# Two attention layers and two gated channel-mix layers on a residual

A Trainium2 kernel in raw Bass, and a series of changes to it. Each change is traced through the code, then its result is given.

The kernel keeps a residual of 8 batches by 512 tokens by 128 features in `X` and runs four phases over it: latent attention, channel mix, rotary causal attention, channel mix. Each phase loops over the 8 batches; the attention phases loop inside over 16 heads and 4 query tiles. VectorE does the normalisation, copies, masks and residual adds, GpSimd the reciprocal square root, ScalarE the exponential and tanh, and TensorE the matmuls and transposes into eight named PSUM banks. Nothing is scheduled automatically: every dependence between engines, and the dependences VectorE has on its own results, is ordered by semaphores, most of which rise by one per batch, head or tile and are awaited at a computed count. One DMA loads `X`, and one DMA stores it after 32 increments of `x_done`.

## The inputs

The reference program's inputs, by name, type and shape:

~~~text
L0_attn_a_x: float32 [8, 512, 128]
L0_attn_a_Wq: float32 [128, 128]
L0_attn_a_Wk: float32 [128, 128]
L0_attn_a_Wv: float32 [128, 128]
L0_attn_a_Wo: float32 [128, 128]
L0_attn_a_W_down_kv: float32 [128, 32]
L0_attn_a_W_up_k: float32 [32, 128]
L0_attn_a_W_up_v: float32 [32, 128]
L0_attn_b_wq: float32 [128, 128]
L0_attn_b_wk: float32 [128, 8]
L0_attn_b_wv: float32 [128, 8]
L0_attn_b_wo: float32 [128, 128]
L0_ffn_W_r: float32 [128, 128]
L0_ffn_W_k: float32 [128, 128]
L0_ffn_W_v: float32 [128, 128]
L0_ffn_mu_r: float32 [128]
L0_ffn_mu_k: float32 [128]
~~~

## The kernel

This version passes the check below.

~~~python
import numpy as np
import concourse.bass as bass
import concourse.mybir as mybir
from contextlib import ExitStack
F32 = mybir.dt.float32
ALU = mybir.AluOpType
ACT = mybir.ActivationFunctionType
AX = mybir.AxisListType
P = 128
B, S = 8, 512
TILES = S // P
H, HD = 16, 8
LAT = 32
CLAMP = 10000.0
EPS = 1e-5
SCALE_A = float(np.float32(1.0) / (np.sqrt(np.float32(P)) + np.float32(1e-8)))
SCALE_B = float(np.float32(1.0) / np.float32(np.sqrt(HD)))
WEIGHTS = ["wq_a", "wk_a", "wv_a", "wo_a", "w_down", "w_up_k", "w_up_v", "wq_b", "wq_b_swapped",
           "wk_b", "wk_b_swapped", "wv_b", "wo_b", "w_r", "w_k", "w_v", "mu_r", "mu_k"]
TABLES = ["identity", "head_mask", "decay", "causal", "rope_cos", "rope_sin"]
def build(nc, dram, out):
    with ExitStack() as ctx:
        def sb(name, shape, dt=F32):
            return ctx.enter_context(nc.sbuf_tensor(name, shape, dt))
        def bank(name):
            return ctx.enter_context(nc.psum_tensor(name, [P, 512], F32))
        def sem(name):
            return ctx.enter_context(nc.semaphore(name))
        X = sb("residual", [P, B, TILES, P])
        w = {n: sb(n + "_sb", list(dram[n].shape)) for n in WEIGHTS + TABLES}
        w_sum = sb("w_sum", [P, P])
        w_sum_t = sb("w_sum_t", [P, P])
        w_lat_t = sb("w_lat_t", [LAT, P])
        w_kk = sb("w_kk", [P, P])
        w_vv = sb("w_vv", [P, P])
        mu_rest = sb("mu_rest", [P, 2])
        half = sb("minus_half", [P, TILES])
        eps = sb("eps", [P, TILES])
        stats = sb("stats", [P, TILES, 6])
        moments = sb("moments", [P, TILES, 2])
        var_eps = sb("var_eps", [P, TILES])
        rstd = sb("rstd", [P, TILES])
        normed = sb("normed", [P, TILES, P])
        xt = sb("xt", [P, 1 + S])
        q_t = sb("q_t", [P, S])
        k_t = sb("k_t", [P, S])
        rot = sb("rot", [P, S])
        v_sb = sb("v_sb", [P, TILES, P])
        q_head = sb("q_head", [P, S])
        w1 = sb("w1", [P, S])
        w2 = sb("w2", [P, S])
        row_max = sb("row_max", [P, 1])
        neg_max = sb("neg_max", [P, 1])
        probs = sb("probs", [P, S])
        probs_t = sb("probs_t", [P, TILES, P])
        row_sum = sb("row_sum", [P, 1])
        row_inv = sb("row_inv", [P, 1])
        o_sb = sb("o_sb", [P, TILES, P])
        o_t = sb("o_t", [P, S])
        mix_r = sb("mix_r", [P, S])
        mix_k = sb("mix_k", [P, S])
        part_r = sb("part_r", [P, S])
        part_k = sb("part_k", [P, S])
        relu_k = sb("relu_k", [P, S])
        act_k = sb("act_k", [P, S])
        gate = sb("gate", [P, S])
        gated = sb("gated", [P, S])
        ps_t, ps_q, ps_k, ps_v, ps_q2, ps_k2, ps_s, ps_o = [
            bank("ps_" + n) for n in ("t", "q", "k", "v", "q2", "k2", "s", "o")]
        loaded = sem("loaded")
        x_loaded = sem("x_loaded")
        names = ("const_ready zeroed w_summed w_sum_tr w_sum_copied lat_done lat_copied kv_folded kv_copied "
                 "stats_done moments_done var_done rstd_done normed_done xt_done xt_copied "
                 "proj_done rot_step proj_copied head_picked scores_done w_step weighted max_done "
                 "exp_done pt_done pt_copied sum_step o_done o_scaled ot_done ot_copied wo_done "
                 "x_done mix_step mixed k_done relu_done k_acted ffn_done gate_done gated_done stored")
        s = {n: sem(n) for n in names.split()}
        block = ctx.enter_context(nc.Block())
        N_LOADS = len(WEIGHTS) + len(TABLES)
        PHASES = ["a", "ffn", "b", "ffn"]
        ATT = {0: 0, 2: 1}
        FFN = {1: 0, 3: 1}
        @block.sync
        def _(sp):
            for t in WEIGHTS + TABLES:
                sp.dma_start(w[t][:], dram[t]).then_inc(loaded, 16)
            sp.dma_start(X[:], dram["x"].rearrange("b (t p) d -> p b t d", p=P)).then_inc(x_loaded, 16)
            sp.wait_ge(s["x_done"], 4 * B)
            sp.dma_start(out.rearrange("b (t p) d -> p b t d", p=P), X[:]).then_inc(s["stored"], 16)
            sp.wait_ge(s["stored"], 16)
        @block.gpsimd
        def _(pool):
            pool.memset(eps[:], EPS)
            pool.memset(half[:], -0.5).then_inc(s["const_ready"], 1)
            pool.wait_ge(s["const_ready"], 1)
            for phase in range(4):
                with pool.Fori(0, B) as b:
                    n = b + (phase * B + 1)
                    pool.wait_ge(s["moments_done"], n)
                    pool.tensor_tensor(var_eps[:], moments[:, :, 1], eps[:], ALU.add).then_inc(s["var_done"], 1)
                    pool.wait_ge(s["var_done"], n)
                    pool.tensor_tensor(rstd[:], var_eps[:], half[:], ALU.pow).then_inc(s["rstd_done"], 1)
        @block.scalar
        def _(act):
            for phase in range(4):
                with act.Fori(0, B) as b:
                    if phase in ATT:
                        with act.Fori(0, H) as h:
                            for qt in range(TILES):
                                m = ((ATT[phase] * B + b) * H + h) * TILES + (qt + 1)
                                act.wait_ge(s["max_done"], m)
                                act.activation(probs[:], w2[:], ACT.Exp, bias=neg_max[:]).then_inc(s["exp_done"], 1)
                    else:
                        act.wait_ge(s["ffn_done"], b + (FFN[phase] * B + 1))
                        act.activation(gate[:], ps_q[:], ACT.Tanh, scale=0.5).then_inc(s["gate_done"], 1)
        @block.tensor
        def _(pe):
            ident = w["identity"]
            pe.wait_ge(loaded, 16 * N_LOADS)
            pe.wait_ge(s["w_summed"], 1)
            pe.transpose(ps_t[:, 0:P], w_sum[:], ident[:]).then_inc(s["w_sum_tr"], 1)
            pe.wait_ge(s["w_sum_copied"], 1)
            pe.matmul(ps_q[0:LAT, 0:P], w["w_down"][:], w_sum_t[:], start=True, stop=True).then_inc(s["lat_done"], 1)
            pe.wait_ge(s["lat_copied"], 1)
            pe.matmul(ps_k[:, 0:P], w_lat_t[:], w["w_up_k"][:], start=True, stop=True)
            pe.matmul(ps_v[:, 0:P], w_lat_t[:], w["w_up_v"][:], start=True, stop=True).then_inc(s["kv_folded"], 1)
            pe.wait_ge(s["kv_copied"], 1)
            def transposed(n):
                pe.wait_ge(s["normed_done"], n)
                for t in range(TILES):
                    last = pe.transpose(ps_t[:, t * P:(t + 1) * P], normed[:, t, :], ident[:])
                last.then_inc(s["xt_done"], 1)
            for phase in range(4):
                with pe.Fori(0, B) as b:
                    n = b + (phase * B + 1)
                    transposed(n)
                    if phase in ATT:
                        a = ATT[phase]
                        na = b + (a * B + 1)
                        pe.wait_ge(s["xt_copied"], n)
                        xs = xt[:, 1:1 + S]
                        wq, wk = (w["wq_a"], w_kk) if a == 0 else (w["wq_b"], w["wk_b"])
                        wv, nv = (w_vv, P) if a == 0 else (w["wv_b"], HD)
                        pe.matmul(ps_q[:], wq[:], xs, start=True, stop=True)
                        pe.matmul(ps_k[:], wk[:], xs, start=True, stop=True)
                        if a:
                            pe.matmul(ps_q2[:], w["wq_b_swapped"][:], xs, start=True, stop=True)
                            pe.matmul(ps_k2[:], w["wk_b_swapped"][:], xs, start=True, stop=True)
                        for t in range(TILES):
                            last = pe.matmul(ps_v[:, t * P:t * P + nv], xt[:, 1 + t * P:1 + (t + 1) * P], wv[:],
                                             start=True, stop=True)
                        last.then_inc(s["proj_done"], 1)
                        with pe.Fori(0, H) as h:
                            pe.wait_ge(s["proj_copied"], na)
                            pe.wait_ge(s["head_picked"], (a * B + b) * H + h + 1)
                            for qt in range(TILES):
                                m = ((a * B + b) * H + h) * TILES + (qt + 1)
                                pe.matmul(ps_s[:], q_head[:, qt * P:(qt + 1) * P], k_t[:], start=True, stop=True)\
                                  .then_inc(s["scores_done"], 1)
                                pe.wait_ge(s["exp_done"], m)
                                for t in range(TILES):
                                    last = pe.transpose(ps_t[:, t * P:(t + 1) * P], probs[:, t * P:(t + 1) * P], ident[:])
                                last.then_inc(s["pt_done"], 1)
                                pe.wait_ge(s["pt_copied"], m)
                                for t in range(TILES):
                                    v = v_sb[:, t, bass.ds(h * HD, HD)] if a == 0 else v_sb[:, t, 0:HD]
                                    last = pe.matmul(ps_o[:, 0:HD], probs_t[:, t, :], v,
                                                     start=(t == 0), stop=(t == TILES - 1))
                                last.then_inc(s["o_done"], 1)
                                pe.wait_ge(s["o_scaled"], m)
                        for t in range(TILES):
                            last = pe.transpose(ps_t[:, t * P:(t + 1) * P], o_sb[:, t, :], ident[:])
                        last.then_inc(s["ot_done"], 1)
                        pe.wait_ge(s["ot_copied"], na)
                        wo = w["wo_a"] if a == 0 else w["wo_b"]
                        for t in range(TILES):
                            last = pe.matmul(ps_v[:, t * P:(t + 1) * P], o_t[:, t * P:(t + 1) * P], wo[:],
                                             start=True, stop=True)
                        last.then_inc(s["wo_done"], 1)
                    else:
                        nf = b + (FFN[phase] * B + 1)
                        pe.wait_ge(s["mixed"], nf)
                        pe.matmul(ps_k[:], w["w_k"][:], mix_k[:], start=True, stop=True).then_inc(s["k_done"], 1)
                        for t in range(TILES):
                            pe.matmul(ps_q[:, t * P:(t + 1) * P], mix_r[:, t * P:(t + 1) * P], w["w_r"][:],
                                      start=True, stop=True)
                        pe.wait_ge(s["k_acted"], nf)
                        for t in range(TILES):
                            last = pe.matmul(ps_v[:, t * P:(t + 1) * P], act_k[:, t * P:(t + 1) * P], w["w_v"][:],
                                             start=True, stop=True)
                        last.then_inc(s["ffn_done"], 1)
        @block.vector
        def _(dve):
            dve.memset(xt[:, 0:1], 0.0).then_inc(s["zeroed"], 1)
            dve.memset(v_sb[:], 0.0).then_inc(s["zeroed"], 1)
            dve.wait_ge(loaded, 16 * N_LOADS)
            dve.tensor_tensor(w_sum[:], w["wk_a"][:], w["wv_a"][:], ALU.add).then_inc(s["w_summed"], 1)
            for i, mu in enumerate(("mu_r", "mu_k")):
                dve.tensor_scalar(mu_rest[:, i:i + 1], w[mu][:], -1.0, 1.0, ALU.mult, ALU.add).then_inc(s["zeroed"], 1)
            dve.wait_ge(s["w_sum_tr"], 1)
            dve.tensor_copy(w_sum_t[:], ps_t[:, 0:P]).then_inc(s["w_sum_copied"], 1)
            dve.wait_ge(s["lat_done"], 1)
            dve.tensor_copy(w_lat_t[:], ps_q[0:LAT, 0:P]).then_inc(s["lat_copied"], 1)
            dve.wait_ge(s["kv_folded"], 1)
            dve.tensor_copy(w_kk[:], ps_k[:, 0:P])
            dve.tensor_copy(w_vv[:], ps_v[:, 0:P]).then_inc(s["kv_copied"], 1)
            dve.wait_ge(s["zeroed"], 4)
            dve.wait_ge(s["kv_copied"], 1)
            dve.wait_ge(x_loaded, 16)
            for phase in range(4):
                with dve.Fori(0, B) as b:
                    n = b + (phase * B + 1)
                    if phase:
                        dve.wait_ge(s["x_done"], n - B)
                    for t in range(TILES):
                        last = dve.bn_stats(stats[:, t, :], X[:, b, t, :])
                    last.then_inc(s["stats_done"], 1)
                    dve.wait_ge(s["stats_done"], n)
                    n = dve.snap(b + (phase * B + 1))
                    for t in range(TILES):
                        last = dve.bn_aggr(moments[:, t, :], stats[:, t, :])
                    last.then_inc(s["moments_done"], 1)
                    dve.wait_ge(s["rstd_done"], n)
                    for t in range(TILES):
                        last = dve.tensor_scalar(normed[:, t, :], X[:, b, t, :], moments[:, t, 0:1], rstd[:, t:t + 1],
                                                 ALU.subtract, ALU.mult)
                    last.then_inc(s["normed_done"], 1)
                    dve.wait_ge(s["xt_done"], n)
                    dve.tensor_copy(xt[:, 1:1 + S], ps_t[:]).then_inc(s["xt_copied"], 1)
                    if phase in ATT:
                        a = ATT[phase]
                        na = b + (a * B + 1)
                        dve.wait_ge(s["proj_done"], na)
                        if a == 0:
                            dve.tensor_copy(q_t[:], ps_q[:])
                            dve.tensor_copy(k_t[:], ps_k[:])
                            dve.tensor_copy(v_sb[:].rearrange("p t d -> p (t d)"), ps_v[:]).then_inc(s["proj_copied"], 1)
                        else:
                            c, sn = w["rope_cos"], w["rope_sin"]
                            k0 = b * 4
                            dve.tensor_tensor(q_t[:], ps_q[:], c[:], ALU.mult)
                            dve.tensor_tensor(rot[:], ps_q2[:], sn[:], ALU.mult).then_inc(s["rot_step"], 1)
                            dve.wait_ge(s["rot_step"], k0 + 1)
                            dve.tensor_tensor(q_t[:], q_t[:], rot[:], ALU.add).then_inc(s["rot_step"], 1)
                            dve.wait_ge(s["rot_step"], k0 + 2)
                            dve.tensor_tensor(k_t[:], ps_k[:], c[:], ALU.mult)
                            dve.tensor_tensor(rot[:], ps_k2[:], sn[:], ALU.mult).then_inc(s["rot_step"], 1)
                            dve.wait_ge(s["rot_step"], k0 + 3)
                            dve.tensor_tensor(k_t[:], k_t[:], rot[:], ALU.add).then_inc(s["rot_step"], 1)
                            dve.tensor_copy(v_sb[:, :, 0:HD], ps_v[:].rearrange("p (t d) -> p t d", d=P)[:, :, 0:HD])\
                               .then_inc(s["proj_copied"], 1)
                        with dve.Fori(0, H) as h:
                            dve.wait_ge(s["proj_copied"], na)
                            mh = (a * B + b) * H + h
                            dve.tensor_scalar(q_head[:], q_t[:], w["head_mask"][:, bass.ds(h, 1)], None, ALU.mult)\
                               .then_inc(s["head_picked"], 1)
                            for qt in range(TILES):
                                m = mh * TILES + (qt + 1)
                                dve.wait_ge(s["scores_done"], m)
                                if a == 0:
                                    dve.tensor_scalar(w1[:], ps_s[:], SCALE_A, -CLAMP, ALU.mult, ALU.max)\
                                       .then_inc(s["w_step"], 1)
                                    dve.wait_ge(s["w_step"], m)
                                    dve.scalar_tensor_tensor(w2[:], w1[:], CLAMP, w["decay"][:, qt, :], ALU.min, ALU.mult)\
                                       .then_inc(s["weighted"], 1)
                                else:
                                    dve.scalar_tensor_tensor(w2[:], ps_s[:], SCALE_B, w["causal"][:, qt, :],
                                                             ALU.mult, ALU.min).then_inc(s["weighted"], 1)
                                dve.wait_ge(s["weighted"], m)
                                dve.reduce_max(row_max[:], w2[:], AX.X).then_inc(s["sum_step"], 1)
                                dve.wait_ge(s["sum_step"], m * 3 - 2)
                                dve.tensor_scalar(neg_max[:], row_max[:], -1.0, None, ALU.mult).then_inc(s["max_done"], 1)
                                dve.wait_ge(s["exp_done"], m)
                                dve.reduce_sum(row_sum[:], probs[:], AX.X).then_inc(s["sum_step"], 1)
                                dve.wait_ge(s["sum_step"], m * 3 - 1)
                                dve.reciprocal(row_inv[:], row_sum[:]).then_inc(s["sum_step"], 1)
                                dve.wait_ge(s["pt_done"], m)
                                dve.tensor_copy(probs_t[:].rearrange("p t d -> p (t d)"), ps_t[:]).then_inc(s["pt_copied"], 1)
                                dve.wait_ge(s["o_done"], m)
                                dve.wait_ge(s["sum_step"], m * 3)
                                dve.tensor_scalar(o_sb[:, qt, bass.ds(h * HD, HD)], ps_o[:, 0:HD], row_inv[:], None,
                                                  ALU.mult).then_inc(s["o_scaled"], 1)
                        dve.wait_ge(s["ot_done"], na)
                        dve.tensor_copy(o_t[:], ps_t[:]).then_inc(s["ot_copied"], 1)
                        dve.wait_ge(s["wo_done"], na)
                        dve.tensor_tensor(X[:, b, :, :].rearrange("p t d -> p (t d)"), ps_v[:],
                                          X[:, b, :, :].rearrange("p t d -> p (t d)"), ALU.add).then_inc(s["x_done"], 1)
                    else:
                        nf = b + (FFN[phase] * B + 1)
                        dve.wait_ge(s["xt_copied"], n)
                        dve.tensor_scalar(part_r[:], xt[:, 0:S], mu_rest[:, 0:1], None, ALU.mult)
                        dve.tensor_scalar(part_k[:], xt[:, 0:S], mu_rest[:, 1:2], None, ALU.mult).then_inc(s["mix_step"], 1)
                        dve.wait_ge(s["mix_step"], nf)
                        dve.scalar_tensor_tensor(mix_r[:], xt[:, 1:1 + S], w["mu_r"][:], part_r[:], ALU.mult, ALU.add)
                        dve.scalar_tensor_tensor(mix_k[:], xt[:, 1:1 + S], w["mu_k"][:], part_k[:], ALU.mult, ALU.add)\
                           .then_inc(s["mixed"], 1)
                        dve.wait_ge(s["k_done"], nf)
                        dve.tensor_scalar(relu_k[:], ps_k[:], 0.0, None, ALU.max).then_inc(s["relu_done"], 1)
                        dve.wait_ge(s["relu_done"], nf)
                        dve.tensor_tensor(act_k[:], relu_k[:], relu_k[:], ALU.mult).then_inc(s["k_acted"], 1)
                        dve.wait_ge(s["gate_done"], nf)
                        dve.scalar_tensor_tensor(gated[:], gate[:], 1.0, ps_v[:], ALU.add, ALU.mult)\
                           .then_inc(s["gated_done"], 1)
                        dve.wait_ge(s["gated_done"], nf)
                        xb = X[:, b, :, :].rearrange("p t d -> p (t d)")
                        dve.scalar_tensor_tensor(xb, gated[:], 0.5, xb, ALU.mult, ALU.add).then_inc(s["x_done"], 1)
def tables():
    i = np.arange(S, dtype=np.float32)
    dist = np.abs(i[:, None] - i[None, :])
    decay = np.exp(np.float32(-0.01 * 0.01) * dist).astype(np.float32)
    causal = np.where(i[:, None] >= i[None, :], np.float32(3.0e38), np.float32(-3.0e38)).astype(np.float32)
    freqs = (np.float32(1.0) / np.float32(1000.0) ** (np.arange(0, HD, 2, dtype=np.float32) / np.float32(HD)))
    ang = i[None, :] * freqs[:, None].astype(np.float32)
    cos, sin = np.cos(ang), np.sin(ang)
    rows = np.arange(P)
    by_tile = lambda m: np.ascontiguousarray(m.reshape(TILES, P, S).transpose(1, 0, 2))
    return {
        "identity": np.eye(P, dtype=np.float32),
        "head_mask": (rows[:, None] // HD == np.arange(H)[None, :]).astype(np.float32),
        "decay": by_tile(decay),
        "causal": by_tile(causal),
        "rope_cos": np.tile(np.concatenate([cos, cos]), (H, 1)).astype(np.float32),
        "rope_sin": np.tile(np.concatenate([-sin, sin]), (H, 1)).astype(np.float32),
    }
def kernel(**inputs):
    import concourse.bacc as bacc
    from concourse.bass_utils import run_bass_kernel_spmd
    x = {k.removeprefix("L0_"): np.ascontiguousarray(v) for k, v in inputs.items()}
    split = np.array([*range(0, HD, 2), *range(1, HD, 2)])
    swap = np.array([*range(1, HD, 2), *range(0, HD, 2)])
    heads = (np.arange(H) * HD)[:, None]
    wq_b = x["attn_b_wq"].T
    wk_b = x["attn_b_wk"]
    arrays = {
        "x": x["attn_a_x"], "wq_a": x["attn_a_Wq"], "wk_a": x["attn_a_Wk"], "wv_a": x["attn_a_Wv"],
        "wo_a": x["attn_a_Wo"], "w_down": x["attn_a_W_down_kv"], "w_up_k": x["attn_a_W_up_k"],
        "w_up_v": x["attn_a_W_up_v"],
        "wq_b": wq_b[:, (heads + split).ravel()], "wq_b_swapped": wq_b[:, (heads + swap).ravel()],
        "wk_b": np.tile(wk_b[:, split], (1, H)), "wk_b_swapped": np.tile(wk_b[:, swap], (1, H)),
        "wv_b": x["attn_b_wv"], "wo_b": x["attn_b_wo"].T,
        "w_r": x["ffn_W_r"].T, "w_k": x["ffn_W_k"].T, "w_v": x["ffn_W_v"].T,
        "mu_r": x["ffn_mu_r"].reshape(P, 1), "mu_k": x["ffn_mu_k"].reshape(P, 1),
        **tables(),
    }
    arrays = {k: np.ascontiguousarray(v) for k, v in arrays.items()}
    nc = bacc.Bacc("TRN2", target_bir_lowering=False, num_devices=1)
    dram = {k: nc.dram_tensor(k + "_dram", v.shape, mybir.dt.from_np(v.dtype), kind="ExternalInput").ap()
            for k, v in arrays.items()}
    out = nc.dram_tensor("out_0_dram", (B, S, P), F32, kind="ExternalOutput").ap()
    build(nc, dram, out)
    result = run_bass_kernel_spmd(nc, [{k + "_dram": v for k, v in arrays.items()}], core_ids=[0])
    return result.results[0]["out_0_dram"]
~~~

## The check

Each version is built for the chip and then run in the instruction-level simulator with its race detector on. The run must end, and the outputs must be finite and agree with the reference within bounds. A version can fail by a data race (a PSUM bank conflict among them), a semaphore race, a deadlock, NaN or inf, wrong values, a read of memory that it has not written, or a refusal by the build. The simulator fills memory that was never written with NaN and refuses most reads of bytes that still belong to an earlier tile.

## Change 1, to the kernel above

~~~diff
--- before.py
+++ after.py
@@ -90,7 +90,6 @@
             sp.wait_ge(s["stored"], 16)
         @block.gpsimd
         def _(pool):
-            pool.memset(eps[:], EPS)
             pool.memset(half[:], -0.5).then_inc(s["const_ready"], 1)
             pool.wait_ge(s["const_ready"], 1)
             for phase in range(4):
~~~

The change removes the GpSimd `memset` that fills `eps` with `EPS`, leaving the `memset` of `half` and the wait on `const_ready`. Two things are to be checked: whether the wait on `const_ready` still orders the write of `half` before the `pow` that reads it, and whether every buffer read by the `tensor_tensor` that produces `var_eps` has been written before that read.

`const_ready` has one increment, attached to `pool.memset(half[:], -0.5)`, and the next line is `pool.wait_ge(s["const_ready"], 1)`. No other engine increments that semaphore, so a value of 1 means that the 128 x 4 values of `half` are written. The `pow` stands in the loop behind that wait, and its read of `half` is ordered.

`eps` is still allocated by `eps = sb("eps", [P, TILES])`. The deleted `memset` was its only writer: the DMA loads fill the 24 tensors of `WEIGHTS + TABLES` and `X`, and no VectorE, ScalarE or TensorE line names `eps`. The reader remains: `pool.tensor_tensor(var_eps[:], moments[:, :, 1], eps[:], ALU.add)`.

In phase 0 with `b` = 0 that instruction waits for `moments_done` at 1, which VectorE gives after four `bn_aggr` instructions that need nothing from GpSimd. The wait passes, and the first `tensor_tensor` reads all 512 values of `eps` unwritten. On a chip, whatever bytes lie there would be added to the variance.

Verdict: it reads memory that it has not written, or goes out of bounds.

Result: the version read memory that it had not written, or went out of bounds.

~~~text
RuntimeError: Attempt to read data for sbuf tensor eps (id: 38) accessed memory that's uninitialized
~~~

## Change 2, to the kernel above

~~~diff
--- before.py
+++ after.py
@@ -216,7 +216,6 @@
                         last = dve.bn_stats(stats[:, t, :], X[:, b, t, :])
                     last.then_inc(s["stats_done"], 1)
                     dve.wait_ge(s["stats_done"], n)
-                    n = dve.snap(b + (phase * B + 1))
                     for t in range(TILES):
                         last = dve.bn_aggr(moments[:, t, :], stats[:, t, :])
                     last.then_inc(s["moments_done"], 1)
@@ -249,8 +248,8 @@
                             dve.tensor_tensor(k_t[:], k_t[:], rot[:], ALU.add).then_inc(s["rot_step"], 1)
                             dve.tensor_copy(v_sb[:, :, 0:HD], ps_v[:].rearrange("p (t d) -> p t d", d=P)[:, :, 0:HD])\
                                .then_inc(s["proj_copied"], 1)
+                        dve.wait_ge(s["proj_copied"], na)
                         with dve.Fori(0, H) as h:
-                            dve.wait_ge(s["proj_copied"], na)
                             mh = (a * B + b) * H + h
                             dve.tensor_scalar(q_head[:], q_t[:], w["head_mask"][:, bass.ds(h, 1)], None, ALU.mult)\
                                .then_inc(s["head_picked"], 1)
~~~

The change deletes the `snap` that recomputes `n` on VectorE and moves VectorE's `proj_copied` wait from inside the head loop to just before it. Two things are to be checked: whether the first `n` still gives the right value at every later wait in the iteration, and whether one `proj_copied` wait orders the writes of `q_t` before every head's read of it.

The first `n` is `b + (phase * B + 1)`, and the deleted line assigns the same formula. Between the two stand only `bn_stats` instructions and waits, and nothing in the body alters `b`. `n` is used afterwards for `rstd_done`, `xt_done` and, in the channel-mix phases, `xt_copied`. Each of these rises once per iteration, through 1 to 32 over four phases of 8 batches, so the thresholds match the counts. GpSimd and TensorE use the same expression without `snap`.

In phase 0 `q_t` is copied first, then `k_t`, then `v_sb`, and the last copy increments `proj_copied`. In phase 2 the rotary add into `q_t` is itself awaited through `rot_step` at `k0 + 2`. The Trainium skill's VectorE page says that its pipeline drain does not make a read after a write on the same engine safe, so a wait is needed. The wait at `na` stands ahead of all 16 heads. The head loop only reads `q_t`; its next write follows a later `proj_done`. One passed wait therefore orders every `q_head` multiplication.

Verdict: it passes the check.

Result: the version passed the check.

## Change 3, to the kernel above

~~~diff
--- before.py
+++ after.py
@@ -97,7 +97,7 @@
                 with pool.Fori(0, B) as b:
                     n = b + (phase * B + 1)
                     pool.wait_ge(s["moments_done"], n)
-                    pool.tensor_tensor(var_eps[:], moments[:, :, 1], eps[:], ALU.add).then_inc(s["var_done"], 1)
+                    pool.tensor_scalar(var_eps[:], moments[:, :, 1], EPS, None, ALU.add).then_inc(s["var_done"], 1)
                     pool.wait_ge(s["var_done"], n)
                     pool.tensor_tensor(rstd[:], var_eps[:], half[:], ALU.pow).then_inc(s["rstd_done"], 1)
         @block.scalar
@@ -150,8 +150,8 @@
                             last = pe.matmul(ps_v[:, t * P:t * P + nv], xt[:, 1 + t * P:1 + (t + 1) * P], wv[:],
                                              start=True, stop=True)
                         last.then_inc(s["proj_done"], 1)
+                        pe.wait_ge(s["proj_copied"], na)
                         with pe.Fori(0, H) as h:
-                            pe.wait_ge(s["proj_copied"], na)
                             pe.wait_ge(s["head_picked"], (a * B + b) * H + h + 1)
                             for qt in range(TILES):
                                 m = ((a * B + b) * H + h) * TILES + (qt + 1)
~~~

The change computes `var_eps` on GpSimd with a `tensor_scalar` adding the immediate `EPS` instead of the `eps` buffer, and moves TensorE's `proj_copied` wait before the head loop. Two things are to be checked: whether the `tensor_scalar` gives the same `var_eps` under the same semaphores, and whether one `proj_copied` wait orders the writes of `k_t` and `v_sb` before every head's reads.

The `tensor_scalar` reads the same column `moments[:, :, 1]` and adds the constant `EPS`, the value with which `pool.memset(eps[:], EPS)` fills every element of the former second operand. It keeps its place behind `moments_done` at `n` and still carries the single `var_done` increment that the `pow` awaits at `n`. Each iteration thus has one increment and one matching wait. VectorE passes `rstd_done` at `n` before its next `bn_aggr`, so neither `moments` nor `var_eps` is rewritten while GpSimd still reads it. `eps` remains written and is simply unread.

`proj_copied` rises once per attention batch, on VectorE's copy into `v_sb`, behind the last write of `k_t` in its in-order queue. TensorE now awaits `na` once, before `pe.Fori(0, H)`. For 16 heads it only reads the two buffers, and VectorE writes them next after the following batch's `proj_done`, which TensorE issues after those heads. `q_head`, which does change per head, keeps its own wait on `head_picked` at `(a * B + b) * H + h + 1`. Every read follows its write.

Verdict: it passes the check.

Result: the version passed the check.
